# A change to a kernel

A Trainium2 kernel in raw Bass for eight cores. Each change is traced through the code before it is run; then its result is given, and at the end why.

## The inputs

From the reference program:

~~~python
kernel_name = 'mk_cond_resid_d2_seqx_r8_51d876'
~~~

The reference program's inputs, by name, type and shape, before any split over the cores:

~~~text
x: float32 [8, 128, 256]
cond_2048: float32 [8, 256]
L0_cond_Wq: float32 [128, 128]
L0_cond_Wo: float32 [128, 128]
L1_cond_ada_w: float32 [256, 1536]
L1_cond_ada_b: float32 [1536]
L1_cond_qkv_w: float32 [256, 6144]
L1_cond_qkv_b: float32 [6144]
L1_cond_out_w: float32 [2048, 256]
L1_cond_out_b: float32 [256]
L1_cond_ffn_w1: float32 [256, 1024]
L1_cond_ffn_b1: float32 [1024]
L1_cond_ffn_w2: float32 [1024, 256]
L1_cond_ffn_b2: float32 [256]
~~~

## The kernel

This version passes the check below. Parts that the changes do not touch are left out, as marked.

~~~python
from contextlib import ExitStack
import concourse.bass as bass
from concourse import mybir
F32 = mybir.dt.float32
F32R = mybir.dt.float32r
ALU = mybir.AluOpType
ACT = mybir.ActivationFunctionType
AX = mybir.AxisListType
P = 128
CORES = 8
T = 256
D = 128
NH0, DK = 8, 16
NH1, DH = 16, 128
DIM, INNER, MLP = T, NH1 * DH, 4 * T
KT = DIM // P
# ... lines 17 to 26 stand in the diff
MB = MLP // P
RAW = 4
AT = 4
# ... lines 30 to 56 stand in the diff
            return ctx.enter_context(nc.sbuf_tensor(name, shape, dt))
        semaphores = {}
        def s(name):
# ... lines 60 to 72 stand in the diff
        mod_b = sb("mod_b", [P, 8])
        gate_bc = sb("gate_bc", [P, 2, DIM])
        gate_bias = sb("gate_bias", [P, 2, DIM])
        minus_half = sb("minus_half", [P, 1])
        stats = sb("stats", [P, 2, 6])
# ... lines 78 to 108 stand in the diff
        raw = sb("raw", [P, RAW, 2 * HPG * DH])
        wv_h = sb("wv_h", [P, GROUPS, KT, HPG * DH], F32R)
        wv_l = sb("wv_l", [P, GROUPS, KT, HPG * DH], F32R)
        wo_h = sb("wo_h", [P, GROUPS, HPG, DIM], F32R)
        wo_l = sb("wo_l", [P, GROUPS, HPG, DIM], F32R)
        x1_h = sb("x1_h", [P, KT, D], F32R)
        x1_l = sb("x1_l", [P, KT, D], F32R)
        qk = sb("qk", [P, 2, 4, D])
        v_sb = sb("v_sb", [P, 2, HPG * DH])
        nmax1 = sb("nmax1", [P, 2, 2])
        nmax1_s = sb("nmax1_s", [P, 2, 2])
        sum1 = sb("sum1", [P, 2, 2])
        inv1 = sb("inv1", [P, 2, 2])
        x2 = sb("x2", [P, DIM])
# ... lines 123 to 148 stand in the diff
        bank_t, bank_o = (banks[5], banks[0]), banks[7]
        bank_a = [banks[6]] * (PAIRS - 2) + [banks[1], banks[2]]
        bank_x2 = banks[3:5]
        bank_h = [banks[i] for i in (0, 1, 2, 5)]
        bank_f = banks[6]
# ... lines 154 to 162 left out
        def ln_rstd(pool, l):
            pool.wait_ge(s(f"ln_moments{l}"), 1)
            pool.tensor_scalar(var_eps[:, l:l + 1], moments[:, l, 1:2], LN_EPS, None, ALU.add).then_inc(s(f"ln_eps{l}"), 1)
# ... lines 166 to 168 left out
        def ln_normal(dve, l, src):
            dve.wait_ge(s(f"ln_rstd{l}"), 1)
            dve.tensor_scalar(xn[:, :], src[:, :], moments[:, l, 0:1], rstd[:, l:l + 1],
                              ALU.subtract, ALU.mult).then_inc(s(f"ln_normal{l}"), 1)
        def ln_turn(pe, l, bank):
            pe.wait_ge(s(f"ln_normal{l}"), 1)
            for k in range(KT):
                pe.transpose(bank[k][:, 0:P], xn[:, k * P:(k + 1) * P], ident[:, :]).then_inc(s(f"ln_turned{l}"), 1)
        def ln_modulate_act(act, l, bank, dst):
            act.wait_ge(s("modulation"), l + 1)
            act.wait_ge(s(f"ln_turned{l}"), 1)
            act.activation(dst[:, 0, :], bank[0][:, 0:P], ACT.Identity, bias=mod[:, 4 * l:4 * l + 1],
                           scale=mod[:, 4 * l + 2:4 * l + 3]).then_inc(s(f"ln_modulated{l}"), 1)
        def ln_modulate_dve(dve, l, bank, dst):
            dve.wait_ge(s("modulation"), l + 1)
            dve.wait_ge(s(f"ln_turned{l}"), 2)
            dve.tensor_scalar(dst[:, 1, :], bank[1][:, 0:P], mod[:, 4 * l + 3:4 * l + 4], mod[:, 4 * l + 1:4 * l + 2],
                              ALU.mult, ALU.add).then_inc(s(f"ln_modulated{l}"), 1)
# ... lines 187 to 192 left out
        def _(sp):
            def load_qk(p):
                sp.dma_start(wqk[:, p, :, :, :].rearrange("p k w n -> p (k w n)"), w_qk[p])\
                  .then_inc(s(f"ld_qk{p}"), 16)
            def load_chunk(i):
                if i >= RAW:
# ... lines 199 to 208 stand in the diff
            sp.dma_start(w_o[:, :, :, :], wo_t).then_inc(s("ld_w_o"), 16)
            load_qk(0)
            load_chunk(1)
            sp.dma_start(rows_bc[:, :], rows.partition_broadcast(P)).then_inc(s("ld_rows"), 16)
            load_qk(1)
# ... lines 214 to 217 left out
            for p in range(3, PAIRS):
# ... lines 219 to 221 left out
                if p == W2_AFTER:
                    sp.wait_ge(s("weighed"), 2)
                    sp.dma_start(w2.rearrange("p m n -> p (m n)"), w_2).then_inc(s("ld_w2"), 16)
            sp.dma_start(w1.rearrange("p k n -> p (k n)"), w_1).then_inc(s("ld_w1"), 16)
            sp.wait_ge(s("result"), 1)
            sp.dma_start(out, result[:, :]).then_inc(s("stored"), 16)
# ... lines 228 to 246 stand in the diff
            for l in range(2):
                last = pool.tensor_scalar(mod_b[:, 4 * l:4 * l + 4], tab[:, ADA_B + 6 * l:ADA_B + 6 * l + 4], 1.0, 0.0,
                                          ALU.mult, ALU.add)
            last.then_inc(s("mod_b_copied"), 1)
# ... lines 251 to 265 stand in the diff
                hi, lo = (t[:, g, :, :].rearrange("p a n -> p (a n)") for t in (hi, lo))
                pool.wait_ge(s(f"ld_chunk{i}"), 16)
                if what == "o":
                    whole = raw[:, i % RAW, :].rearrange("p (j n) -> p j n", j=HPG)
                    pool.tensor_tensor(whole, whole, gate_bc[:, 0, :].unsqueeze(1).to_broadcast([P, HPG, DIM]), ALU.mult)\
                        .then_inc(s("weights_gated"), 1)
                    pool.wait_ge(s("weights_gated"), g + 1)
                pool.tensor_scalar(hi, raw[:, i % RAW, :], 1.0, 0.0, ALU.mult, ALU.add).then_inc(s("weights_high"), 1)
                pool.wait_ge(s("weights_high"), i + 1)
                pool.tensor_tensor(lo, raw[:, i % RAW, :], hi.bitcast(F32), ALU.subtract)\
# ... lines 276 to 279 left out
            pool.wait_ge(s("gates_read"), 1)
            pool.wait_ge(s("ld_rows"), 16)
            pool.tensor_tensor(gate_bc[:, :, :].rearrange("p g n -> p (g n)"), gate_bc[:, :, :].rearrange("p g n -> p (g n)"),
                               rows_bc[:, GATE_ROWS:GATE_ROWS + 2 * DIM], ALU.add).then_inc(s("gates"), 1)
            pool.wait_ge(s("gates"), 1)
            for i in range(3, len(CHUNKS)):
                split(i)
            for i in range(SPLIT_MB // 2):
# ... lines 288 to 291 left out
                pool.tensor_scalar(w2_h[:, two, :], w2[:, two, :], 1.0, 0.0, ALU.mult, ALU.add).then_inc(s("w2_high"), 1)
                pool.wait_ge(s("w2_high"), i + 1)
                pool.tensor_tensor(w2_l[:, two, :], w2[:, two, :], w2_h[:, two, :].bitcast(F32), ALU.subtract)\
                    .then_inc(s("w2_split"), 1)
            ln_rstd(pool, 1)
            pool.wait_ge(s("x_base"), 1)
            pool.tensor_tensor(x_base[:, :], x_base[:, :], x2[:, :], ALU.add).then_inc(s("x_base"), 1)
        @blk.tensor
        def _(pe):
# ... lines 301 to 352 stand in the diff
                    for k in range(KT):
                        mm = pe.matmul(bank_mod[l][:, i:i + 1], ada[:, k, col * P:(col + 1) * P], temb[:, k:k + 1],
                                       start=(k == 0), stop=(k == KT - 1))
                mm.then_inc(s("modulation_products"), 1)
            def gates(k):
                if k == 0:
                    pe.wait_ge(s("temb_wide"), 1)
                pe.matmul(bank_gates[:, :].rearrange("p (g n) -> p g n", g=2), temb_wide[:, k, :],
                          ada[:, k, :].rearrange("p (h g n) -> p h g n", h=2, g=3)[:, :, 2, :],
                          start=(k == 0), stop=(k == KT - 1)).then_inc(s("gate_products"), 1)
            def weigh(bank, a, k, columns):
                for half in range(2):
                    for j in range(4):
                        h = 4 * a + j
                        mm = pe.matmul(bank[32 * j:32 * j + 32, 0:P], columns(k, h, half),
# ... lines 368 to 385 stand in the diff
            def project(a):
# ... lines 387 to 443 stand in the diff
                    pe.wait_ge(s("qk_biased"), p - 1)
                for w in range(4):
                    for k in range(KT):
                        mm = pe.matmul(bank_qk[p % 2][:, w * D:(w + 1) * D], wqk[:, p, k, w, :], x1[:, k, :],
                                       start=(k == 0), stop=(k == KT - 1))
                mm.then_inc(s("qk_products"), 1)
            def project_v(g):
# ... lines 451 to 456 stand in the diff
                    mm = three(pe, bank_v[:, :], x1_h[:, k, :], x1_l[:, k, :], wv_h[:, g, k, :], wv_l[:, g, k, :],
                               k == 0, k == KT - 1)
                mm.then_inc(s("v_products"), 1)
            def scores(p):
                if p >= 2:
                    pe.wait_ge(s("exps1"), p - 1)
                pe.wait_ge(s("qk_biased"), p + 1)
                for a in range(2):
                    mm = pe.matmul(bank_s[p % 2][:, a * D:(a + 1) * D], qk[:, p % 2, 2 * a, :], qk[:, p % 2, 2 * a + 1, :],
                                   start=True, stop=True)
                mm.then_inc(s("scores"), 1)
            def turn(p):
                pe.wait_ge(s("probs"), p + 1)
                if 1 <= p < PAIRS - 1:
                    pe.wait_ge(s("probs_t"), p)
                for a in range(2):
                    mm = pe.transpose(bank_t[p // (PAIRS - 1)][:, a * D:(a + 1) * D], prob[:, p % 2, a, :], ident[:, :])
                mm.then_inc(s("probs_turned"), 1)
# ... lines 475 to 483 stand in the diff
                    mm = pe.matmul(bank_a[p][:, a * D:(a + 1) * D], v_sb[:, (p // 2) % 2, j * DH:(j + 1) * DH],
                                   prob_t[:, p % 2, a * D:(a + 1) * D], start=True, stop=True)
                mm.then_inc(s("attended"), 1)
            def out_project(p):
                pe.wait_ge(s("attention_low"), p + 1)
                if p % 2 == 0:
                    pe.wait_ge(s("weights_split"), chunk_no("o", p // 2) + 1)
                for a in range(2):
                    j = 2 * (p % 2) + a
                    if p < PAIRS - 1:
                        mm = three(pe, bank_o[:, 0:DIM], at_h[:, p % AT, a, :], at_l[:, p % AT, a, :],
                                   wo_h[:, p // 2, j, :], wo_l[:, p // 2, j, :], p == 0 and a == 0, False)
                    else:
                        mm = pe.matmul(bank_o[:, 0:DIM], at_last[:, a, :], last_w_o[:, j, :], start=False, stop=(a == 1))
                mm.then_inc(s("out_products"), 1)
            pe.wait_ge(s("ln_modulated0"), KT)
# ... lines 500 to 504 left out
            for p in range(PAIRS - 2):
# ... lines 506 to 513 left out
            turn(PAIRS - 2)
            out_project(PAIRS - 5)
            attend(PAIRS - 2)
            out_project(PAIRS - 4)
            turn(PAIRS - 1)
            out_project(PAIRS - 3)
            attend(PAIRS - 1)
# ... lines 521 to 529 stand in the diff
                    pe.wait_ge(s("ld_w1"), 16)
                if m >= len(bank_h):
                    pe.wait_ge(s("hidden"), m - len(bank_h) + 1)
                for k in range(KT):
                    mm = pe.matmul(bank_h[m % len(bank_h)][:, 0:D], w1[:, k, m * P:(m + 1) * P], x2_t[:, k, :],
                                   start=(k == 0), stop=(k == KT - 1))
                mm.then_inc(s("hidden_products"), 1)
            def ffn_out(m):
                start, stop = m == 0, m == MB - 1
                if m < SPLIT_MB:
                    pe.wait_ge(s("w2_split"), m // 2 + 1)
                    pe.wait_ge(s("hidden_low"), m + 1)
                    three(pe, bank_f[:, 0:DIM], hidden_h[:, m, :], hidden_l[:, m, :], w2_h[:, m, :], w2_l[:, m, :],
                          start, stop)
                else:
                    pe.wait_ge(s("w2_gated"), m // 2 + 1)
                    pe.wait_ge(s("hidden"), m + 1)
                    mm = pe.matmul(bank_f[:, 0:DIM], hidden[:, m, :], w2[:, m, :], start=start, stop=stop)
                if m == MB - 1:
                    mm.then_inc(s("ffn_products"), 1)
            for m in range(3):
                ffn_in(m)
            for m in range(MB):
                if m + 3 < MB:
                    ffn_in(m + 3)
# ... lines 555 to 574 stand in the diff
                act.wait_ge(s("value_columns_zeroed"), 1)
                v = bank_values[:, 0:2 * P].rearrange("p (k h e) -> p k h e", k=2, h=NH0)
                for half in range(2):
                    for k in range(2):
                        last = act.activation(v_cols[:, k, :, half, 16 * half:16 * half + 16], v[:, k, :, :], ACT.Copy)
                last.then_inc(s("value_columns"), 1)
# ... lines 581 to 592 stand in the diff
                    act.wait_ge(s("out_products"), p - AT + 1)
                for a in range(2):
                    h = 2 * p + a
                    last = act.activation(at_h[:, p % AT, a, :], bank_a[p][:, a * D:(a + 1) * D], ACT.Identity,
                                          bias=qkv_b[:, 2 * NH1 + h:2 * NH1 + h + 1], scale=1.0)
                last.then_inc(s("attention_high"), 1)
            def softmax_exp(p):
# ... lines 600 to 603 left out
                for a in range(2):
                    last = act.activation(prob[:, p % 2, a, :], bank_s[p % 2][:, a * D:(a + 1) * D], ACT.Exp,
                                          bias=nmax1_s[:, p % 2, a:a + 1], scale=SCALE1, accum_out=sum1[:, p % 2, a:a + 1])
                last.then_inc(s("exps1"), 1)
            def values_out(g):
# ... lines 609 to 611 left out
                act.activation(v_sb[:, g % 2, :], bank_v[:, :], ACT.Copy).then_inc(s("v_read"), 1)
            def probs_out(p):
# ... lines 614 to 616 left out
                act.activation(prob_t[:, p % 2, :], bank_t[p // (PAIRS - 1)][:, 0:2 * D], ACT.Copy).then_inc(s("probs_t"), 1)
# ... lines 618 to 620 left out
            for p in range(PAIRS - 2):
# ... lines 622 to 625 left out
                if p == PAIRS - 3:
                    probs_out(PAIRS - 2)
                softmax_exp(p + 2)
            attention_high(PAIRS - 2)
            probs_out(PAIRS - 1)
            act.activation(warm[:, 1:2], nmax1_s[:, 0, 0:1], ACT.Gelu)
            ln_modulate_act(act, 1, bank_x2, x2_t)
            for m in range(MB):
                act.wait_ge(s("hidden_products"), m + 1)
                act.activation(hidden[:, m, :], bank_h[m % len(bank_h)][:, 0:D], ACT.Gelu,
# ... lines 636 to 679 stand in the diff
                dve.reciprocal(inv_sum0[:, a, :], bank_sums[a][:, 0:P]).then_inc(s("inverse_sums"), 1)
                dve.wait_ge(s("inverse_sums"), a + 1)
                dve.wait_ge(s("weighed"), a + 1)
                dve.tensor_tensor(context0[:, a, :], bank_context[a][:, 0:P], inv_sum0[:, a, :], ALU.mult)\
                   .then_inc(s("normalised"), 1)
            def modulation(l):
                dve.wait_ge(s("modulation_products"), l + 1)
                if l == 0:
# ... lines 688 to 712 stand in the diff
            dve.tensor_tensor(xm[:, :], bank_out0[:, 0:T], x_in[:, :], ALU.add).then_inc(s("layer0_out"), 1)
            ln_moments(dve, 0, xm, s("layer0_out"))
            ln_normal(dve, 0, xm)
            modulation(0)
            ln_modulate_dve(dve, 0, bank_x1, x1)
            dve.wait_ge(s("x1_high"), 1)
            dve.tensor_tensor(x1_l[:, :, :], x1[:, :, :], x1_h[:, :, :].bitcast(F32), ALU.subtract)\
               .then_inc(s("x1_low"), 1)
            def qk_biased(p):
# ... lines 722 to 724 left out
                bias = qkv_b[:, 0:2 * NH1].rearrange("p (w h) -> p h w", w=2)[:, 2 * p:2 * p + 2, :]
                dve.tensor_tensor(qk[:, p % 2, :, :].rearrange("p (a w) n -> p a w n", a=2),
                                  bank_qk[p % 2][:, :].rearrange("p (a w n) -> p a w n", a=2, w=2),
                                  bias.unsqueeze(3).to_broadcast([P, 2, 2, D]), ALU.add).then_inc(s("qk_biased"), 1)
            def softmax_max(p):
                dve.wait_ge(s("scores"), p + 1)
                dve.tensor_reduce(nmax1[:, p % 2, :], bank_s[p % 2][:, 0:2 * D].rearrange("p (a t) -> p a t", a=2),
                                  AX.X, ALU.max, negate=True).then_inc(s("row_max1"), 1)
# ... lines 733 to 735 left out
                dve.tensor_scalar(nmax1_s[:, p % 2, :], nmax1[:, p % 2, :], SCALE1, None, ALU.mult)\
                   .then_inc(s("row_max_scaled1"), 1)
            def softmax_divide(p):
# ... lines 739 to 741 left out
                dve.tensor_tensor(prob[:, p % 2, :, :], prob[:, p % 2, :, :],
                                  inv1[:, p % 2, :].unsqueeze(2).to_broadcast([P, 2, D]), ALU.mult)\
                   .then_inc(s("probs"), 1)
            def attention_low(p):
                dve.wait_ge(s("attention_high"), p + 1)
                for a in range(2):
                    h = 2 * p + a
                    last = dve.scalar_tensor_tensor(out=at_l[:, p % AT, a, :], in0=bank_a[p][:, a * D:(a + 1) * D],
                                                    scalar=qkv_b[:, 2 * NH1 + h:2 * NH1 + h + 1],
                                                    in1=at_h[:, p % AT, a, :].bitcast(F32), op0=ALU.add, op1=ALU.subtract)
                last.then_inc(s("attention_low"), 1)
            def attention_whole(p):
                dve.wait_ge(s("attended"), p + 1)
                dve.tensor_tensor(at_last[:, :, :], bank_a[p][:, 0:2 * D].rearrange("p (a n) -> p a n", a=2),
                                  qkv_b[:, 2 * NH1 + 2 * p:2 * NH1 + 2 * p + 2].unsqueeze(2).to_broadcast([P, 2, D]),
                                  ALU.add).then_inc(s("attention_low"), 1)
# ... lines 758 to 764 left out
            def gate_biases():
                dve.wait_ge(s("gates"), 1)
                dve.tensor_tensor(gate_bias[:, :, :], gate_bc[:, :, :],
                                  rows_bc[:, OUT_B_ROW:].rearrange("p (g n) -> p g n", g=2), ALU.mult)\
                   .then_inc(s("gate_bias"), 1)
            def gate_w2(i):
# ... lines 771 to 773 left out
                dve.tensor_tensor(w2[:, two, :], w2[:, two, :], gate_bc[:, 1, :].unsqueeze(1).to_broadcast([P, 2, DIM]),
                                  ALU.mult).then_inc(s("w2_gated"), 1)
            def residuals():
                dve.wait_ge(s("gate_bias"), 1)
                dve.tensor_tensor(x_gate[:, :], xm[:, :], gate_bias[:, 0, :], ALU.add).then_inc(s("x_gate"), 1)
                dve.tensor_tensor(x_base[:, :], xm[:, :], gate_bias[:, 1, :], ALU.add).then_inc(s("x_base"), 1)
            for p in range(PAIRS - 2):
# ... lines 781 to 784 left out
                elif p <= MB // 2:
# ... lines 786 to 791 left out
            attention_low(PAIRS - 2)
            attention_whole(PAIRS - 1)
            dve.wait_ge(s("out_products"), PAIRS)
            dve.wait_ge(s("x_gate"), 1)
            dve.tensor_tensor(x2[:, :], bank_o[:, 0:DIM], x_gate[:, :], ALU.add).then_inc(s("attention_out"), 1)
# ... lines 797 to 799 left out
            ln_modulate_dve(dve, 1, bank_x2, x2_t)
            for m in range(SPLIT_MB):
                dve.wait_ge(s("hidden"), m + 1)
                dve.tensor_copy(hidden_h[:, m, :], hidden[:, m, :]).then_inc(s("hidden_high"), 1)
                dve.wait_ge(s("hidden_high"), m + 1)
                dve.tensor_tensor(hidden_l[:, m, :], hidden[:, m, :], hidden_h[:, m, :].bitcast(F32), ALU.subtract)\
                   .then_inc(s("hidden_low"), 1)
            dve.wait_ge(s("ffn_products"), 1)
            dve.wait_ge(s("x_base"), 2)
            dve.tensor_tensor(result[:, :], bank_f[:, 0:DIM], x_base[:, :], ALU.add).then_inc(s("result"), 1)
def lay_out(inputs):
    import numpy as np
    c = np.ascontiguousarray
# ... lines 813 to 820 stand in the diff
    qkv = i["L1_cond_qkv_w"].reshape(KT, P, 3, NH1, DH)
    w_qk = qkv[:, :, 0:2].reshape(KT, P, 2, PAIRS, 2, DH).transpose(3, 1, 0, 4, 2, 5).reshape(PAIRS, P, KT * 4 * DH)
# ... lines 823 to 829 stand in the diff
        "w_2": c(i["L1_cond_ffn_w2"].reshape(MB, P, DIM).transpose(1, 0, 2).reshape(P, MB * DIM)),
        "rows": np.concatenate([i["L1_cond_ada_b"][2 * DIM:3 * DIM], i["L1_cond_ada_b"][5 * DIM:6 * DIM],
                                i["L1_cond_out_b"], i["L1_cond_ffn_b2"]]),
# ... lines 833 to 842 stand in the diff
    import concourse.bacc as bacc
    from concourse.bass_utils import run_bass_kernel_spmd
    nc = bacc.Bacc("TRN2", target_bir_lowering=False, num_devices=CORES)
    cores = lay_out(inputs)
    aps = {n: nc.dram_tensor(n + "_dram", a.shape, mybir.dt.from_np(a.dtype), kind="ExternalInput").ap()
           for n, a in cores[0].items()}
    aps["out"] = nc.dram_tensor("out_dram", (D, DIM), F32, kind="ExternalOutput").ap()
    build_program(nc, **aps)
    result = run_bass_kernel_spmd(nc, [{n + "_dram": a for n, a in core.items()} for core in cores],
                                  core_ids=list(range(CORES)))
    return np.stack([result.results[b]["out_dram"] for b in range(CORES)])
~~~

## The check

Each version is built for the chip and then run in the instruction-level simulator with its race detector on. The run must end, and the outputs must be finite and agree with the reference within bounds. A version can fail by a data race, a semaphore race, a deadlock, NaN or inf, wrong values, a read of memory that it has not written, or a refusal by the build. The simulator fills memory that was never written with NaN and refuses most reads of bytes that still belong to an earlier tile.

## Change 1, to the kernel above

~~~diff
--- before.py
+++ after.py
@@ -17,10 +17,11 @@
 NEG = 1e30
 LN_EPS = 1e-6
 SCALE1 = float(DH) ** -0.5
-HEAD_ROWS = 64
-MASK_ROW = 3 * DK
-MAX_ROW = MASK_ROW + 3
-HEAD_PAIRS = NH0 // 2
+HEAD_ROWS = 32
+MASK_ROW = DK
+MAX_ROW = DK + 1
+TILES = 2
+TILE_HEADS = NH0 // TILES
 PAIRS = NH1 // 2
 HPG = 4
 GROUPS = NH1 // HPG
@@ -30,27 +31,22 @@
 W2_AFTER = 3
 V_STEPS = (0, 3, 5)
 SPLIT_MB = MB - 2
-BUSY = (8, 2, 2, 1, 1, 3, 1, 4, 3)
-ROLES, TEMB, ADA_B, QKV_B, B1 = 0, 7, 9, 21, 69
-TABLE = 77
+BUSY = (10, 2, 2, 4, 3)
+X_IN, MASK, W_REP = 0, T, 2 * T
+FRONT = 2 * T + TILES * P
+ROLES, TEMB, ADA_B, QKV_B, B1, W_Q = 0, 2, 4, 16, 64, 72
+TABLE = 72 + P
 GATE_ROWS, OUT_B_ROW, B2_ROW = 0, 2 * DIM, 3 * DIM
 def row_roles():
     import numpy as np
-    t = np.zeros((P, 7), np.float32)
-    t[1, 4] = -1.0
-    for i in range(2):
-        o = i * HEAD_ROWS
-        t[o:o + 3 * DK, 2] = DK ** -0.5
-        t[o + DK:o + 2 * DK, 1] = -1.0
-        t[o + 2 * DK:o + 3 * DK, 0] = -1.0
-        t[o + MASK_ROW:o + MASK_ROW + 3, 2] = NEG
-        t[o + MASK_ROW:o + MASK_ROW + 3, 3] = -NEG
-        t[o + MASK_ROW + 1, 1] = -1.0
-        t[o + MASK_ROW + 2, 0] = -1.0
-        t[o + MAX_ROW:o + MAX_ROW + 2, 3] = 1.0
-    t[:, 5:7] = t[:, 1:2] * t[:, 2:4]
+    t = np.zeros((P, 2), np.float32)
+    for j in range(TILE_HEADS):
+        o = j * HEAD_ROWS
+        t[o:o + DK, 0] = DK ** -0.5
+        t[o + MASK_ROW] = NEG, -NEG
+        t[o + MAX_ROW, 1] = 1.0
     return t
-def build_program(nc, x, cond, table, rows, wq_rep, wq_t, wo_t, ada_w, w_qk, w_v, w_out, w_1, w_2, out):
+def build_program(nc, front, table, rows, wo_t, ada_w, w_qk, w_v, w_out, w_1, w_2, out):
     ctx = ExitStack()
     with ctx:
         def sb(name, shape, dt=F32):
@@ -60,13 +56,16 @@
             if name not in semaphores:
                 semaphores[name] = ctx.enter_context(nc.semaphore("s_" + name))
             return semaphores[name]
+        head = sb("head", [P, FRONT])
+        x_in, mask_bc = head[:, X_IN:X_IN + T], head[:, MASK:MASK + T]
+        w_rep = head[:, W_REP:].rearrange("p (g n) -> p g n", g=TILES)
         tab = sb("tab", [P, TABLE])
         rows_bc = sb("rows_bc", [P, 4 * DIM])
-        role = tab[:, ROLES:ROLES + 7]
+        role = tab[:, ROLES:ROLES + 2]
         temb = tab[:, TEMB:TEMB + KT]
         qkv_b = tab[:, QKV_B:QKV_B + 3 * NH1]
+        w_q = tab[:, W_Q:W_Q + P]
         ident = sb("ident", [P, P])
-        x_in = sb("x_in", [P, T])
         ada = sb("ada", [P, KT, 6 * DIM])
         temb_wide = sb("temb_wide", [P, KT, P])
         mod = sb("mod", [P, 8])
@@ -78,31 +77,20 @@
         moments = sb("moments", [P, 2, 2])
         var_eps = sb("var_eps", [P, 2])
         rstd = sb("rstd", [P, 2])
-        mask_bc = sb("mask_bc", [P, T])
         x_masked = sb("x_masked", [P, T])
-        mask_high = sb("mask_high", [2, T], F32R)
-        mask_parts = sb("mask_parts", [2, T], F32R)
-        mask_rows = sb("mask_rows", [2, P], F32R)
-        w_rep = sb("w_rep", [P, HEAD_PAIRS, P])
-        w_q = sb("w_q", [P, P])
+        mask_row = sb("mask_row", [1, P])
         w_o = sb("w_o", [P, 2, 2, P])
         ones_c = sb("ones_c", [P, 2, 32])
-        minus_low = sb("minus_low", [2, 1])
         ones = nc.const_aps.tensor(1.0, [P, P], F32)
-        zh = sb("zh", [P, HEAD_PAIRS, T], F32R)
-        zr = sb("zr", [P, HEAD_PAIRS, T])
-        zrh = sb("zrh", [P, HEAD_PAIRS, T], F32R)
-        left = sb("left", [P, HEAD_PAIRS, T], F32R)
-        left_max = sb("left_max", [P, HEAD_PAIRS, T], F32R)
-        right = sb("right", [P, HEAD_PAIRS, T], F32R)
-        nmax = sb("nmax", [P, NH0, 2])
-        max_cols = sb("max_cols", [P, HEAD_PAIRS, 2, P])
+        left = sb("left", [P, TILES, T])
+        right = sb("right", [P, TILES, T])
+        left_max = sb("left_max", [P, TILES, T])
+        max_cols = sb("max_cols", [P, TILES, 2, P])
         v_cols = sb("v_cols", [P, 2, NH0, 2, 32])
         inv_sum0 = sb("inv_sum0", [P, 2, P])
         context0 = sb("context0", [P, 2, P])
         xm = sb("xm", [P, DIM])
         exp0 = sb("exp0", [P, NH0, 2, T])
-        z = exp0[:, 0:2, :, :].rearrange("p h k t -> p (h k) t")
         w1 = exp0[:, 0:4, :, :].rearrange("p h k t -> p (h k t)").rearrange("p (k n) -> p k n", k=KT)
         w2 = exp0[:, 4:8, :, :].rearrange("p h k t -> p (h k t)").rearrange("p (m n) -> p m n", m=MB)
         wqk = sb("wqk", [P, PAIRS, KT, 4, DH])
@@ -123,26 +111,25 @@
         warm = sb("warm", [P, 2])
         w2_h, w2_l = (t[:, 0:2, :, :].rearrange("p g k n -> p (g k n)").rearrange("p (m n) -> p m n", m=MB)
                       for t in (wv_h, wv_l))
-        xn = v_cols[:, 0, 0:4, :, :].rearrange("p h a e -> p (h a e)")
-        x1 = v_cols[:, 1, 0:4, :, :].rearrange("p h a e -> p (h a e)").rearrange("p (k n) -> p k n", k=KT)
-        x2_t = x_masked[:, :].rearrange("p (k n) -> p k n", k=KT)
-        result = inv_sum0[:, :, :].rearrange("p a n -> p (a n)")
-        prob = max_cols[:, 0:2, :, :]
-        prob_t = max_cols[:, 2:4, :, :].rearrange("p a g n -> p a (g n)")
-        at_h = left_max[:, :, :].rearrange("p a (j n) -> p a j n", j=2)
-        at_l = zh[:, :, :].rearrange("p a (j n) -> p a j n", j=2)
-        at_last = w_o[:, 0, :, :]
-        x_gate = w_rep[:, 0:2, :].rearrange("p g n -> p (g n)")
-        x_base = w_rep[:, 2:4, :].rearrange("p g n -> p (g n)")
-        hidden_h, hidden_l = (t[:, :, :].rearrange("p g (a n) -> p (g a) n", a=2) for t in (zrh, right))
-        hidden = zr[:, :, :].rearrange("p g (a n) -> p (g a) n", a=2)
+        xn = sb("xn", [P, DIM])
+        x1 = sb("x1", [P, KT, D])
+        x2_t = sb("x2_t", [P, KT, D])
+        result = sb("result", [P, DIM])
+        prob = sb("prob", [P, 2, 2, D])
+        prob_t = sb("prob_t", [P, 2, 2 * D])
+        at_h = sb("at_h", [P, AT, 2, D], F32R)
+        at_l = sb("at_l", [P, AT, 2, D], F32R)
+        at_last = sb("at_last", [P, 2, D])
+        x_gate = sb("x_gate", [P, DIM])
+        x_base = sb("x_base", [P, DIM])
+        hidden = sb("hidden", [P, MB, D])
+        hidden_h, hidden_l = (t[:, 2, :, :].rearrange("p k n -> p (k n)").rearrange("p (m n) -> p m n", m=MB)
+                              for t in (wv_h, wv_l))
         banks = [ctx.enter_context(nc.psum_tensor(f"bank{i}", [P, 512], F32)) for i in range(8)]
-        bank_z = (banks[0], banks[1], banks[6], banks[7])
-        bank_q, bank_k = banks[2:6], banks[0:2]
-        bank_values, bank_gates, bank_m = banks[6], banks[6], banks[7]
-        bank_mod, bank_spare = (banks[7], banks[0]), banks[6][:, 3 * P:]
-        bank_sums, bank_context, bank_out0 = (banks[6], banks[3]), (banks[2], banks[4]), banks[5]
-        bank_x1 = banks[2:4]
+        bank_z, bank_values, bank_warm = banks[4:6], banks[6], banks[7]
+        bank_sums, bank_context, bank_out0 = (banks[0], banks[4]), (banks[1], banks[5]), banks[6]
+        bank_gates, bank_mod = banks[2], (banks[3], banks[0])
+        bank_x1 = banks[4:6]
         bank_qk = banks[0:2]
         bank_v = banks[2]
         bank_s = banks[3:5]
@@ -199,10 +186,7 @@
                     sp.wait_ge(s("weights_split"), i - RAW + 1)
                 what, g = CHUNKS[i]
                 sp.dma_start(raw[:, i % RAW, :], (w_v if what == "v" else w_out)[g]).then_inc(s(f"ld_chunk{i}"), 16)
-            sp.dma_start(x_in[:, :], x).then_inc(s("ld_x"), 16)
-            for n in range(2):
-                sp.dma_start(w_rep[:, 2 * n:2 * n + 2, :], wq_rep[n]).then_inc(s(f"ld_w_rep{n}"), 16)
-            sp.dma_start(w_q[:, :], wq_t).then_inc(s("ld_w_q"), 16)
+            sp.dma_start(head[:, :], front).then_inc(s("ld_front"), 16)
             for k in range(KT):
                 sp.dma_start(ada[:, k, :], ada_w[k]).then_inc(s("ld_ada"), 16)
             load_chunk(0)
@@ -228,19 +212,17 @@
             sp.wait_ge(s("stored"), 16)
         @blk.gpsimd
         def _(pool):
-            pool.memset(mask_rows[:, :].bitcast(F32), 0.0).then_inc(s("zeroed"), 1)
+            pool.memset(mask_row[:, :], 0.0).then_inc(s("zeroed"), 1)
             pool.memset(ident[:, :], 0.0).then_inc(s("zeroed"), 1)
             pool.memset(ones_c[:, :, :], 0.0).then_inc(s("zeroed"), 1)
-            pool.memset(minus_low[:, :], -1.0).then_inc(s("zeroed"), 1)
-            pool.memset(max_cols[:, :, :, :], 0.0).then_inc(s("max_columns_zeroed"), 1)
-            pool.wait_ge(s("zeroed"), 4)
-            pool.memset(minus_low[0:1, :], 0.0).then_inc(s("constants"), 1)
-            pool.memset(mask_rows[:, :].bitcast(F32).rearrange("p (i r) -> p i r", i=2)[:, :, MASK_ROW:MASK_ROW + 3], 1.0)\
+            pool.wait_ge(s("zeroed"), 3)
+            pool.memset(mask_row[:, :].rearrange("p (j r) -> p j r", j=TILE_HEADS)[:, :, MASK_ROW:MASK_ROW + 1], 1.0)\
                 .then_inc(s("constants"), 1)
             pool.affine_select(out=ident[:, :], in_=ident[:, :], compare_op=ALU.not_equal, fill=1.0, base=0,
                                pattern=[[-1, P]], channel_multiplier=1).then_inc(s("constants"), 1)
             for a in range(2):
                 pool.memset(ones_c[:, a, 16 * a:16 * a + 16], 1.0).then_inc(s("constants"), 1)
+            pool.memset(max_cols[:, :, :, :], 0.0).then_inc(s("max_columns_zeroed"), 1)
             pool.memset(v_cols[:, :, :, :, :], 0.0).then_inc(s("value_columns_zeroed"), 1)
             pool.memset(minus_half[:, :], -0.5).then_inc(s("exponent"), 1)
             pool.wait_ge(s("ld_table"), 16)
@@ -251,15 +233,6 @@
             pool.wait_ge(s("mod_b_copied"), 1)
             scales = mod_b[:, :].rearrange("p (l i) -> p l i", l=2)[:, :, 2:4]
             pool.tensor_scalar(scales, scales, 1.0, None, ALU.add).then_inc(s("mod_b"), 1)
-            for g in range(HEAD_PAIRS):
-                pool.wait_ge(s("queries_read"), g + 1)
-                pool.tensor_scalar(zr[:, g, :], z[:, g, :], role[:, 2:3], role[:, 3:4], ALU.mult, ALU.add)\
-                    .then_inc(s("right_scaled"), 1)
-                if g >= 2:
-                    pool.wait_ge(s("right_scaled"), g + 1)
-                    pool.wait_ge(s("right_high"), g + 1)
-                    pool.tensor_tensor(right[:, g, :], zr[:, g, :], zrh[:, g, :].bitcast(F32), ALU.add)\
-                        .then_inc(s("right_last"), 1)
             def split(i):
                 what, g = CHUNKS[i]
                 hi, lo = (wv_h, wv_l) if what == "v" else (wo_h, wo_l)
@@ -301,52 +274,50 @@
             def keep_busy(n, bank):
                 for _ in range(n):
                     pe.matmul(bank[:, 0:P], ones, ones, start=True, stop=True)
+            def mask_rows(g):
+                if g == 0:
+                    pe.wait_ge(s("constants"), 4)
+                    pe.wait_ge(s("ld_front"), 16)
+                pe.matmul(bank_z[g][:, 0:T], mask_row[:, :], mask_bc[0:1, :], start=True, stop=False)
             def queries(g):
                 if g == 0:
                     pe.wait_ge(s("masked_x"), 1)
-                if g % 2 == 0:
-                    pe.wait_ge(s(f"ld_w_rep{g // 2}"), 16)
-                pe.matmul(bank_z[g][:, 0:T], w_rep[:, g, :], x_masked[:, :], start=True, stop=False)
-                if g == 0:
-                    pe.wait_ge(s("constants"), 5)
-                    pe.wait_ge(s("mask_parts"), 1)
-                pe.matmul(bank_z[g][:, 0:T], mask_rows[:, :], mask_parts[:, :], start=False, stop=True)\
+                pe.matmul(bank_z[g][:, 0:T], w_rep[:, g, :], x_masked[:, :], start=False, stop=True)\
                   .then_inc(s("queries"), 1)
-            def scores_qk(h):
-                if h % 2 == 0:
-                    pe.wait_ge(s("left"), h // 2 + 1)
-                    pe.wait_ge(s("right" if h < 4 else "right_last"), h // 2 % 2 + 1)
-                if h >= len(bank_q):
-                    pe.wait_ge(s("row_max"), h - len(bank_q) + 1)
-                g, o = h // 2, HEAD_ROWS * (h % 2)
-                for k in range(2):
-                    mm = pe.matmul(bank_q[h % 4][:, k * T:(k + 1) * T], left[o:o + MAX_ROW, g, k * P:(k + 1) * P],
-                                   right[o:o + MAX_ROW, g, :], start=True, stop=True)
-                mm.then_inc(s("scores_q"), 1)
-            def scores_kq(h):
-                if h % 2 == 0:
-                    pe.wait_ge(s("left_with_max"), 1 + h // 2)
-                if h >= 2:
-                    pe.wait_ge(s("exps"), h - 1)
-                g, o = h // 2, HEAD_ROWS * (h % 2)
-                for k in range(2):
-                    mm = pe.matmul(bank_k[h % 2][:, k * T:(k + 1) * T],
-                                   right[o:o + MAX_ROW + 2, g, k * P:(k + 1) * P],
-                                   left_max[o:o + MAX_ROW + 2, g, :], start=True, stop=True)
-                mm.then_inc(s("scores_k"), 1)
-            def max_rows(g):
-                pe.wait_ge(s("max_columns"), g + 1)
-                if g:
-                    pe.wait_ge(s("left_with_max"), g)
-                for k in range(2):
-                    mm = pe.transpose(bank_m[:, k * P:(k + 1) * P], max_cols[:, g, k, :], ident[:, :])
-                mm.then_inc(s("max_rows"), 1)
             def values():
-                pe.wait_ge(s("ld_w_q"), 16)
+                pe.wait_ge(s("ld_table"), 16)
                 for k in range(2):
                     mm = pe.matmul(bank_values[:, k * P:(k + 1) * P], x_in[:, k * P:(k + 1) * P], w_q[:, :],
                                    start=True, stop=True)
                 mm.then_inc(s("values"), 1)
+            def scores_qk(g):
+                pe.wait_ge(s("left"), g + 1)
+                pe.wait_ge(s("right"), g + 1)
+                for k in range(2):
+                    for j in range(TILE_HEADS):
+                        o = HEAD_ROWS * j
+                        if g == 1 and k == 0 and j == 2:
+                            pe.wait_ge(s("value_columns"), 1)
+                        mm = pe.matmul(banks[TILE_HEADS * g + j][:, k * T:(k + 1) * T],
+                                       left[o:o + MAX_ROW, g, k * P:(k + 1) * P], right[o:o + MAX_ROW, g, :],
+                                       start=True, stop=True)
+                        if k == 1:
+                            mm.then_inc(s("scores_q"), 1)
+            def max_rows(g):
+                pe.wait_ge(s("row_max"), TILE_HEADS * (g + 1))
+                for k in range(2):
+                    mm = pe.transpose(banks[TILE_HEADS * g][:, k * P:(k + 1) * P], max_cols[:, g, k, :], ident[:, :])
+                mm.then_inc(s("max_rows"), 1)
+            def scores_kq(g):
+                pe.wait_ge(s("left_with_max"), g + 1)
+                for k in range(2):
+                    for j in range(TILE_HEADS):
+                        o = HEAD_ROWS * j
+                        mm = pe.matmul(banks[TILE_HEADS * g + j][:, k * T:(k + 1) * T],
+                                       right[o:o + MAX_ROW + 1, g, k * P:(k + 1) * P],
+                                       left_max[o:o + MAX_ROW + 1, g, :], start=True, stop=True)
+                        if k == 1:
+                            mm.then_inc(s("scores_k"), 1)
             def modulation(l):
                 for i in range(4):
                     col = 6 * l + i
@@ -368,18 +339,12 @@
                                        exp0[:, h, k, half * P:(half + 1) * P],
                                        start=(k == 0 and half == 0), stop=(k == 1 and half == 1))
                 return mm
-            def sums(a, k):
-                if k == 0:
-                    pe.wait_ge(s("exps"), 4 * a + 4)
-                    if a == 0:
-                        pe.wait_ge(s("value_columns"), 1)
-                    else:
-                        pe.wait_ge(s("row_max"), NH0)
-                mm = weigh(bank_sums[a], a, k, lambda k, h, half: ones_c[:, half, :])
-                if k == 1:
-                    mm.then_inc(s("summed"), 1)
+            def sums(a):
+                pe.wait_ge(s("exps"), TILE_HEADS * (a + 1))
+                for k in range(2):
+                    mm = weigh(bank_sums[a], a, k, lambda k, h, half: ones_c[:, half, :])
+                mm.then_inc(s("summed"), 1)
             def context(a):
-                pe.wait_ge(s("row_max"), NH0)
                 for k in range(2):
                     mm = weigh(bank_context[a], a, k, lambda k, h, half: v_cols[:, k, h, half, :])
                 mm.then_inc(s("weighed"), 1)
@@ -387,57 +352,37 @@
                 pe.wait_ge(s("normalised"), a + 1)
                 if a == 0:
                     pe.wait_ge(s("ld_w_o"), 16)
-                    pe.wait_ge(s("row_max"), NH0)
                 for half in range(2):
                     mm = pe.matmul(bank_out0[:, half * P:(half + 1) * P], w_o[:, a, half, :], context0[:, a, :],
                                    start=(a == 0 and half == 0), stop=(a == 1 and half == 1))
                 mm.then_inc(s("projected"), 1)
-            keep_busy(BUSY[0], bank_m)
-            for g in range(3):
+            keep_busy(BUSY[0], bank_warm)
+            for g in range(TILES):
+                mask_rows(g)
+            for g in range(TILES):
                 queries(g)
+            values()
             scores_qk(0)
             scores_qk(1)
-            queries(3)
-            scores_qk(2)
-            scores_qk(3)
-            pe.wait_ge(s("queries_high"), HEAD_PAIRS)
-            keep_busy(BUSY[1], bank_m)
-            values()
-            keep_busy(BUSY[2], bank_k[0])
+            pe.wait_ge(s("row_max"), 1)
+            keep_busy(BUSY[1], banks[0])
             max_rows(0)
-            keep_busy(BUSY[3], bank_k[0])
-            scores_qk(4)
-            scores_qk(5)
-            scores_qk(6)
-            keep_busy(BUSY[4], bank_k[0])
-            scores_qk(7)
+            pe.wait_ge(s("row_max"), 2)
+            keep_busy(BUSY[2], banks[1])
             scores_kq(0)
+            max_rows(1)
             scores_kq(1)
-            max_rows(1)
-            pe.wait_ge(s("value_columns"), 1)
-            keep_busy(BUSY[5], bank_spare)
-            scores_kq(2)
-            scores_kq(3)
-            max_rows(2)
-            keep_busy(BUSY[6], bank_spare)
-            sums(0, 0)
-            scores_kq(4)
-            scores_kq(5)
-            max_rows(3)
-            sums(0, 1)
-            scores_kq(6)
-            scores_kq(7)
+            sums(0)
             context(0)
-            sums(1, 0)
-            sums(1, 1)
+            pe.wait_ge(s("ld_ada"), 16 * KT)
+            for k in range(KT):
+                gates(k)
+            sums(1)
             context(1)
             project(0)
             project(1)
-            pe.wait_ge(s("ld_ada"), 16 * KT)
-            gates(0)
             modulation(0)
             ln_turn(pe, 0, bank_x1)
-            gates(1)
             def project_qk(p):
                 pe.wait_ge(s(f"ld_qk{p}"), 16)
                 if p >= 2:
@@ -451,6 +396,7 @@
                 pe.wait_ge(s("weights_split"), chunk_no("v", g) + 1)
                 if g == 0:
                     pe.wait_ge(s("x1_low"), 1)
+                    pe.wait_ge(s("gates_read"), 1)
                 else:
                     pe.wait_ge(s("v_read"), g)
                 for k in range(KT):
@@ -475,9 +421,7 @@
             def attend(p):
                 pe.wait_ge(s("probs_t"), p + 1)
                 pe.wait_ge(s("v_read"), p // 2 + 1)
-                if p == 0:
-                    pe.wait_ge(s("gates_read"), 1)
-                elif p < PAIRS - 2:
+                if 0 < p < PAIRS - 2:
                     pe.wait_ge(s("attention_low"), p)
                 for a in range(2):
                     j = 2 * (p % 2) + a
@@ -521,9 +465,9 @@
             out_project(PAIRS - 2)
             out_project(PAIRS - 1)
             modulation(1)
-            keep_busy(BUSY[7], bank_h[1])
+            keep_busy(BUSY[3], bank_h[1])
             ln_turn(pe, 1, bank_x2)
-            keep_busy(BUSY[8], bank_h[1])
+            keep_busy(BUSY[4], bank_h[1])
             def ffn_in(m):
                 if m == 0:
                     pe.wait_ge(s("ln_modulated1"), KT)
@@ -555,20 +499,14 @@
                 ffn_out(m)
         @blk.scalar
         def _(act):
-            act.dma_start(mask_bc[:, :], cond.partition_broadcast(P)).then_inc(s("ld_mask"), 16)
             act.dma_start(tab[:, :], table).then_inc(s("ld_table"), 16)
             act.activation(warm[:, 0:1], ones[:, 0:1], ACT.Exp)
-            act.wait_ge(s("ld_table"), 16)
-            for g in range(HEAD_PAIRS):
+            for g in range(TILES):
                 act.wait_ge(s("queries"), g + 1)
-                act.activation(z[:, g, :], bank_z[g][:, 0:T], ACT.Copy).then_inc(s("queries_read"), 1)
-                act.activation(zh[:, g, :], bank_z[g][:, 0:T], ACT.Copy).then_inc(s("queries_high"), 1)
-                act.wait_ge(s("queries_read"), g + 1)
-                act.activation(zrh[:, g, :], z[:, g, :], ACT.Identity,
-                               bias=role[:, 6:7], scale=role[:, 5:6]).then_inc(s("right_high"), 1)
+                act.activation(left[:, g, :], bank_z[g][:, 0:T], ACT.Copy).then_inc(s("left"), 1)
             def exponentials(h):
                 act.wait_ge(s("scores_k"), h + 1)
-                act.activation(exp0[:, h, :, :].rearrange("p k t -> p (k t)"), bank_k[h % 2][:, :], ACT.Exp)\
+                act.activation(exp0[:, h, :, :].rearrange("p k t -> p (k t)"), banks[h][:, :], ACT.Exp)\
                    .then_inc(s("exps"), 1)
             def value_columns():
                 act.wait_ge(s("values"), 1)
@@ -581,12 +519,12 @@
             value_columns()
             for h in range(NH0):
                 exponentials(h)
+            act.wait_ge(s("gate_products"), KT)
+            act.activation(gate_bc[:, :, :].rearrange("p g n -> p (g n)"), bank_gates[:, :], ACT.Copy)\
+               .then_inc(s("gates_read"), 1)
             ln_modulate_act(act, 0, bank_x1, x1)
             act.wait_ge(s("ln_modulated0"), KT)
             act.activation(x1_h[:, :, :], x1[:, :, :], ACT.Copy).then_inc(s("x1_high"), 1)
-            act.wait_ge(s("gate_products"), KT)
-            act.activation(gate_bc[:, :, :].rearrange("p g n -> p (g n)"), bank_gates[:, :], ACT.Copy)\
-               .then_inc(s("gates_read"), 1)
             def attention_high(p):
                 act.wait_ge(s("attended"), p + 1)
                 if p >= AT:
@@ -636,44 +574,26 @@
                                bias=tab[:, B1 + m:B1 + m + 1], scale=1.0).then_inc(s("hidden"), 1)
         @blk.vector
         def _(dve):
-            dve.wait_ge(s("ld_mask"), 16)
-            dve.wait_ge(s("ld_x"), 16)
+            dve.wait_ge(s("ld_front"), 16)
             dve.tensor_tensor(x_masked[:, :], x_in[:, :], mask_bc[:, :], ALU.mult).then_inc(s("masked_x"), 1)
-            dve.tensor_copy(mask_high[:, :], mask_bc[0:2, :]).then_inc(s("mask_high"), 1)
-            dve.wait_ge(s("constants"), 1)
-            dve.wait_ge(s("mask_high"), 1)
-            dve.scalar_tensor_tensor(out=mask_parts[:, :], in0=mask_high[:, :].bitcast(F32), scalar=minus_low[:, :],
-                                     in1=mask_bc[0:2, :], op0=ALU.mult, op1=ALU.add).then_inc(s("mask_parts"), 1)
-            dve.wait_ge(s("ld_table"), 16)
-            dve.tensor_copy(temb_wide[:, :, :], temb[:, :].unsqueeze(2).to_broadcast([P, KT, P])).then_inc(s("temb_wide"), 1)
-            def left_operand(g):
-                dve.wait_ge(s("queries_high"), g + 1)
-                dve.scalar_tensor_tensor(out=left[:, g, :], in0=zh[:, g, :].bitcast(F32), scalar=role[:, 0:1],
-                                         in1=z[:, g, :], op0=ALU.mult, op1=ALU.add).then_inc(s("left"), 1)
             def right_operand(g):
-                dve.wait_ge(s("right_scaled"), g + 1)
-                dve.wait_ge(s("right_high"), g + 1)
-                dve.tensor_tensor(right[:, g, :], zr[:, g, :], zrh[:, g, :].bitcast(F32), ALU.add)\
+                if g == 0:
+                    dve.wait_ge(s("ld_table"), 16)
+                dve.wait_ge(s("queries"), g + 1)
+                dve.tensor_scalar(right[:, g, :], bank_z[g][:, 0:T], role[:, 0:1], role[:, 1:2], ALU.mult, ALU.add)\
                    .then_inc(s("right"), 1)
             def row_max(h):
+                g, j = divmod(h, TILE_HEADS)
+                if h == 0:
+                    dve.wait_ge(s("max_columns_zeroed"), 1)
                 dve.wait_ge(s("scores_q"), h + 1)
-                dve.tensor_reduce(nmax[:, h, :], bank_q[h % 4][:, :].rearrange("p (k t) -> p k t", k=2),
-                                  AX.X, ALU.max, negate=True).then_inc(s("row_max"), 1)
-            def max_high(g):
-                if g == 0:
-                    dve.wait_ge(s("max_columns_zeroed"), 1)
-                dve.wait_ge(s("row_max"), 2 * g + 2)
-                dve.tensor_copy(max_columns(g)[:, :, :, MAX_ROW].bitcast(F32R), nmax[:, 2 * g:2 * g + 2, :])\
-                   .then_inc(s("max_high"), 1)
-            def max_low(g):
-                dve.wait_ge(s("max_high"), g + 1)
-                dve.tensor_tensor(max_columns(g)[:, :, :, MAX_ROW + 1], nmax[:, 2 * g:2 * g + 2, :],
-                                  max_columns(g)[:, :, :, MAX_ROW], ALU.subtract).then_inc(s("max_columns"), 1)
-            def max_columns(g):
-                return max_cols[:, g, :, :].rearrange("p k (i r) -> p i k r", i=2)
+                dve.tensor_reduce(max_cols[:, g, :, HEAD_ROWS * j + MAX_ROW],
+                                  banks[h][:, :].rearrange("p (k t) -> p k t", k=2), AX.X, ALU.max, negate=True)\
+                   .then_inc(s("row_max"), 1)
             def left_with_max(g):
                 dve.wait_ge(s("max_rows"), g + 1)
-                dve.tensor_tensor(left_max[:, g, :], bank_m[:, 0:T], left[:, g, :].bitcast(F32), ALU.add)\
+                dve.wait_ge(s("left"), g + 1)
+                dve.tensor_tensor(left_max[:, g, :], banks[TILE_HEADS * g][:, 0:T], left[:, g, :], ALU.add)\
                    .then_inc(s("left_with_max"), 1)
             def divide(a):
                 dve.wait_ge(s("summed"), a + 1)
@@ -688,25 +608,15 @@
                     dve.wait_ge(s("mod_b"), 1)
                 dve.tensor_tensor(mod[:, 4 * l:4 * l + 4], bank_mod[l][:, 0:4], mod_b[:, 4 * l:4 * l + 4], ALU.add)\
                    .then_inc(s("modulation"), 1)
-            left_operand(0)
-            right_operand(0)
-            left_operand(1)
-            row_max(0)
-            right_operand(1)
-            row_max(1)
-            for g in range(HEAD_PAIRS - 1):
-                max_high(g)
-                if g == 0:
-                    left_operand(2)
-                row_max(2 * g + 2)
-                max_low(g)
-                if g == 0:
-                    left_operand(3)
-                row_max(2 * g + 3)
-                left_with_max(g)
-            max_high(HEAD_PAIRS - 1)
-            max_low(HEAD_PAIRS - 1)
-            left_with_max(HEAD_PAIRS - 1)
+            for g in range(TILES):
+                right_operand(g)
+            for h in range(TILE_HEADS + 1):
+                row_max(h)
+            left_with_max(0)
+            for h in range(TILE_HEADS + 1, NH0):
+                row_max(h)
+            left_with_max(1)
+            dve.tensor_copy(temb_wide[:, :, :], temb[:, :].unsqueeze(2).to_broadcast([P, KT, P])).then_inc(s("temb_wide"), 1)
             divide(0)
             divide(1)
             dve.wait_ge(s("projected"), 2)
@@ -813,8 +723,7 @@
     i = {k: np.asarray(v) for k, v in inputs.items()}
     wq_t = i["L0_cond_Wq"].T
     rep = np.zeros((P, NH0, HEAD_ROWS), np.float32)
-    for n in range(3):
-        rep[:, :, n * DK:(n + 1) * DK] = wq_t.reshape(P, NH0, DK)
+    rep[:, :, 0:DK] = wq_t.reshape(P, NH0, DK)
     wo_t = np.zeros((4, 2, DK, 2, 2, D), np.float32)
     for half in range(2):
         wo_t[:, half, :, :, half, :] = i["L0_cond_Wo"].T.reshape(2, 4, DK, D).transpose(1, 2, 0, 3)
@@ -823,7 +732,7 @@
     w_v = qkv[:, :, 2].reshape(KT, P, GROUPS, HPG * DH).transpose(2, 1, 0, 3).reshape(GROUPS, P, KT * HPG * DH)
     w_out = i["L1_cond_out_w"].reshape(GROUPS, HPG, DH, DIM).transpose(0, 2, 1, 3).reshape(GROUPS, P, HPG * DIM)
     shared = {
-        "wq_rep": c(rep.reshape(P, 2, HEAD_PAIRS // 2, P).transpose(1, 0, 2, 3)), "wq_t": c(wq_t), "wo_t": wo_t.reshape(P, 2, 2, D),
+        "wo_t": wo_t.reshape(P, 2, 2, D),
         "ada_w": i["L1_cond_ada_w"].reshape(KT, P, 6 * DIM),
         "w_qk": c(w_qk), "w_v": c(w_v), "w_out": c(w_out),
         "w_1": c(i["L1_cond_ffn_w1"].reshape(KT, P, MLP).transpose(1, 0, 2).reshape(P, KT * MLP)),
@@ -833,10 +742,11 @@
     }
     cores = []
     for b in range(CORES):
+        front = np.concatenate([i["x"][b], np.broadcast_to(i["cond_2048"][b], (P, T)), rep.reshape(P, TILES * P)], axis=1)
         table = np.concatenate([
             row_roles(), i["cond_2048"][b].reshape(KT, P).T, i["L1_cond_ada_b"].reshape(12, P).T,
-            i["L1_cond_qkv_b"].reshape(3 * NH1, DH).T, i["L1_cond_ffn_b1"].reshape(MB, P).T], axis=1)
-        cores.append({"x": i["x"][b], "cond": i["cond_2048"][b], "table": c(table), **shared})
+            i["L1_cond_qkv_b"].reshape(3 * NH1, DH).T, i["L1_cond_ffn_b1"].reshape(MB, P).T, wq_t], axis=1)
+        cores.append({"front": c(front), "table": c(table), **shared})
     return cores
 def kernel(**inputs):
     import numpy as np
~~~

### Trace

1. Hunks in order.
- Constants: HEAD_ROWS 32, MASK_ROW 16, MAX_ROW 17, TILES 2, TILE_HEADS 4; BUSY has 5 entries; new table offsets; `row_roles` has two columns.
- SBUF: `head` [P,768] holds `x_in`, `mask_bc`, `w_rep`; `w_q` moves into `tab`. The split buffers go; `left`, `right`, `left_max`, `max_cols` become two-tile F32. `xn`, `x1`, `prob`, `at_h`, `hidden` and others get own storage; `hidden_h/l` alias group 2 of `wv_h/wv_l`.
- PSUM: `bank_z` 4,5; values 6; warm 7; sums 0,4; context 1,5; out0 6; gates 2; mod 3,0; x1 4,5.
- SP: one `ld_front` load. Pool: `mask_row`, three `zeroed`, four `constants`; the query scaling goes.
- PE: new mask, query, score, maximum and sum order; `gates_read` wait moves to `project_v`.
- ACT: `left` copies, bank-per-head exponentials, earlier gate copy. DVE: `right_operand`, `row_max` into `max_cols`, `left_with_max`. Host: `front`, `table`.

2. Does SBUF still hold it? Bytes per partition:
- head 3072, tab 800, rows 4096, ident 512, ada 12288, temb_wide 1024: 21792.
- mod pair 64, gates 4096, small statistics 84: 26036.
- x_masked 1024, mask_row 512, w_o 2048, ones_c 256: 29876.
- left/right/left_max/max_cols 8192, v_cols 4096, inv_sum0/context0 2048, xm 1024, exp0 16384: 61620.
- wqk 32768, raw 16384, four split weights 65536: 176308.
- x1_h/l 2048, qk and v_sb 8192, x2 1024, small 72: 187644.
- New: xn/x1/x2_t/result 4096, prob pair 4096, at pair 8192, at_last/x_gate/x_base 3072, hidden 4096: 211196.
The Trainium skill's SBUF page gives about 208 KiB usable, or about 212,800. The margin is about 1,600 bytes. The definition of `last_w_o` and the constant storage are unseen, so this fits on the printed lines only.

3. Do the host layouts agree? `table` has 2+2+12+48+8+128 = 200 columns, equal to TABLE. `front` has 256+256+256 = 768. Head h=5 is g=1, j=1 and starts at column 128+32 of the flattened `rep`, which matches `w_rep[:, 1, 32:48]`. Names match the `build_program` signature.

4. Is the score algebra kept? Row 16 of z is the mask, because `mask_row` is one at 16, 48, 80, 112 and `rep` is zero there. `right` row 16 is NEG·mask−NEG; row 17 is 1. `left` row 17 is 0, and `left_max` row 17 is the negated maximum. The first score uses 17 rows and the second 18, so the maximum is added once. Products are now F32 instead of split F32R, so the low parts are no longer needed.

5. Are constants written before use? `mask_row`, `ident` and `ones_c` are zeroed and Pool waits `zeroed` 3. The mask ones, `affine_select` and two memsets give `constants` 4, which `mask_rows(0)` awaits. `row_max(0)` waits `max_columns_zeroed`. These close.

6. Are the row tiles legal? Operands start at 0, 32, 64, 96 with 17 or 18 rows, as the TensorE page permits. For g=0 heads write banks 0–3, for g=1 banks 4–7. Thus two row tiles never share a bank within a call; k=0 and k=1 of one bank use the same row tile.

7. Is a score bank overwritten early? `scores_qk(1)` writes 4,5 after `left` 2 and `right` 2, and bank 6 after `value_columns`. Bank 7 had only PE writes. `keep_busy` on bank 0 follows `row_max` 1, on bank 1 `row_max` 2. `max_rows(0)` waits 4, `max_rows(1)` waits 8. `scores_kq(0)` follows `left_with_max` 1 and hence the last reader of bank 0. Head 7 similarly has all eight maxima finished.

8. Can the order stall? DVE runs maxima 0–4, `left_with_max(0)`, maxima 5–7. PE has issued both `scores_qk` before `max_rows(0)`, and `scores_kq(0)` needs only DVE's first addition. `values` precedes `scores_qk(1)`, so ACT reaches `value_columns`. `gates(0)` waits `temb_wide`, issued after `left_with_max(1)`, whose `max_rows(1)` is already queued. No cycle appears.

9. Are later banks free? `sums(0)` waits `exps` 4, freeing 0–3; gates use 2. `sums(1)` waits 8, freeing 4–7 for context, out0 and mod. `project_v(0)` awaits `gates_read` before bank 2. The modulation read of bank 3 precedes `qk_biased` 1 on DVE, which `scores(0)` awaits. `ln_turn` on 4,5 follows both normalisations through layer0_out.

10. Do the new aliases survive? `hidden_h[:, m]` occupies wv_h group 2 and is written after `hidden`, well after `project_v(2)`; w2_h uses groups 0 and 1. w1/w2 still cover exp0, with `weighed` 2 before the w2 load.

11. Who reads `bank_z`? ACT: `act.wait_ge(s("queries"), g + 1)` then `act.activation(left[:, g, :], bank_z[g][:, 0:T], ACT.Copy)`. DVE: `dve.wait_ge(s("queries"), g + 1)` then `dve.tensor_scalar(right[:, g, :], bank_z[g][:, 0:T], ...)`. For g=0 both read bank 4, all 128 partitions, after `queries` 1; for g=1 bank 5 after `queries` 2. Does either wait for the other? DVE waits only `ld_table` besides; ACT issued that load and does not wait for DVE. `left` and `right` are awaited by PE, and only later does DVE await `left`. Nothing orders the two reads. The PSUM page states that a ScalarE read against a VectorE read on one bank × quadrant raises the collision and mostly returns wrong data. Elsewhere shared banks are ordered: `attention_low` waits `attention_high`, and `ln_modulate` uses one bank per engine. The removed code had ACT alone read `bank_z`.

12. Weighing: the unseen lines and tight SBUF are secondary. The paired reads of banks 4 and 5 share one release and are likely to overlap. They are the first fault met, before any score. The bytes are only read, so a detector that considers byte hazards alone would let them through; that leaves real chance of a pass. The forecast is a bank conflict on `bank_z`.

Verdict before the run: it fails with a data race (chance of passing: 45 in 100).

### Result

The version failed with a data race.

~~~text
PsumBankConflict: PSUM bank conflict (core 0): Activation READ(bank4) and the earlier DVE READ(bank4) both use PSUM bank 4, partitions 0-31, and nothing orders them: the earlier instruction is DVE instruction #2 and engine Activation is only synchronized with DVE instructions through #1.
Prior Instruction I-827 : DVE TensorScalarPtr wait:S[s_queries]>=1 out=[dt.float32@right_set:[[512, 128], [1, 256]]] in=[dt.float32@bank4_set:[[512, 128], [1, 256]], dt.float32@tab_set:[[200, 128], [1, 1]], dt.float32@tab_set+1:[[200, 128], [1, 1]]] op0=AluOpType.mult reverse0=False op1=AluOpType.add reverse1=False apply_transpose=False is_tensor_scalar_addr=False is_scalar_tensor_tensor=False is_tensor_tensor_scan=False negate_second_output=False  update:S[s_right]++1
Current Instruction I-677 : ACT Activation wait:S[s_queries]>=1 out=[dt.float32@left_set:[[512, 128], [1, 256]]] in=[dt.float32@bank4_set:[[512, 128], [1, 256]], 0, 1, 0] func=ActivationFunctionType.Copy  update:S[s_left]++1
~~~

## Trying a fix

Step 11 found this fault. Prior I-827 is the DVE `right` read and current I-677 the ACT `left` read; both wait `s_queries>=1` on bank 4. ACT knows DVE only through #1, `masked_x`, while I-827 is #2. Waiting `left` instead orders both tiles, bank 5 included.

~~~diff
--- before.py
+++ after.py
@@ -580,5 +580,5 @@
                 if g == 0:
                     dve.wait_ge(s("ld_table"), 16)
-                dve.wait_ge(s("queries"), g + 1)
+                dve.wait_ge(s("left"), g + 1)
                 dve.tensor_scalar(right[:, g, :], bank_z[g][:, 0:T], role[:, 0:1], role[:, 1:2], ALU.mult, ALU.add)\
                    .then_inc(s("right"), 1)
~~~

ACT increments `left` when its read of `bank_z[g]` completes, after `queries` g+1, so the DVE read follows both the matmul and ACT. ACT never waits for DVE between its two `left` copies, so no cycle arises. `scores_qk(1)` still awaits `left` 2 and `right` 2 before rewriting banks 4 and 5. No storage is added. The later banks look ordered on the printed lines; the remaining risk is a hidden fault in the new score path or its large mask values. Chance of passing: 86 in 100.

The patched version passed the check.

The pass confirms that waiting for `left` orders the two readers of `bank_z`, on banks 4 and 5, and that no second fault of this check was hidden behind the first. It does not prove a chip run, since none was made. The patch cures the fault with only the order it needs. It gives up the overlap of the ACT and DVE reads of one tile; both engines still read PSUM directly. No other printed place needs mending.

## Why change 1 failed

The rule is the Trainium skill's, on its PSUM page: accesses by two different engines to one bank × 32-partition quadrant must be ordered, two reads included. Before the change ACT alone read `bank_z`, and DVE and Pool worked on SBUF copies. On a chip, reads that overlap would raise an error status and mostly return wrong data. No chip run is shown.

The trace in hindsight. Step 11 decided it, and it holds.

Step 9 is false in "freeing 4–7 for context, out0 and mod": `bank_context` is banks 1 and 5, and `bank_mod` is banks 3 and 0. The `exps` 4 wait in `sums(0)` ends the exponentials' use of banks 0, 1 and 3. The use of bank 0 by `modulation(1)` comes much later, after the attention layer has used that bank again.

Step 12's doubt about "a detector that considers byte hazards alone" is settled: this one reports read against read by bank and partitions. The check's own list names a data race but no PSUM bank conflict; the result shows that this check counts such a conflict as a data race.

Step 2's sum of 211196 recounts correctly but left out the constant storage, as it said. The failing version reached the simulator, so the build accepted its storage; the patched version keeps the same allocations.

To carry over. When a change lets a second engine read a PSUM result straight from its bank, check that the two engines' reads of that bank and quadrant are ordered with each other. One producer semaphore that releases both readers orders neither.
